# Attention stage: row-maximum and weight transposes moved out of the score slots into a turn of the transposed-score PSUM ring, both evacuated by the scalar engine

A Trainium2 kernel in raw Bass, reviewed for correctness before it was run.

## The reference

~~~python
import numpy as np
import jax
import jax.numpy as jnp
def _softmax(x, axis=-1):
    return jax.nn.softmax(x, axis=axis)
def _gelu(x):
    return jax.nn.gelu(x, approximate=True)
def _silu(x):
    return jax.nn.silu(x)
def _sigmoid(x):
    return jax.nn.sigmoid(x)
def _layernorm(x, axis=-1, eps=1e-05):
    m = jnp.mean(x, axis=axis, keepdims=True)
    v = jnp.var(x, axis=axis, keepdims=True)
    return (x - m) / jnp.sqrt(v + eps)
def _scatter_add(tgt, idx, src, axis=0):
    return tgt.at[idx].add(src)
def _segment_sum(src, seg, n):
    return jax.ops.segment_sum(src, seg, n)
kernel_name = 'mk_xattn_ffn_d1_seqx_r4_aff8f9'
def setup_inputs(seed: int=0):
    np.random.seed(seed)
    _w = jnp.asarray
    def _rec_inputs():
        import jax
        import jax.numpy as jnp
        _rk = jax.random.key(seed)
        x = 7.22e-05 + 1 * jax.random.normal(jax.random.fold_in(_rk, 1), (4, 512, 512), jnp.float32)
        _lenS = 512 - jax.random.randint(jax.random.fold_in(_rk, 7), (4,), 0, max(1, 512 // 4) + 1, jnp.int32)
        _lenS2 = 512 - jax.random.randint(jax.random.fold_in(_rk, 8), (4,), 0, max(1, 512 // 4) + 1, jnp.int32)
        _ctx_1024P = jax.random.normal(jax.random.fold_in(_rk, 11), (4, 16, 256), jnp.float32)
        _ctx_1024c = jax.random.dirichlet(jax.random.fold_in(_rk, 511), 0.3 * jnp.ones((16,), jnp.float32), (4, 512))
        _ctx_1024t = jnp.einsum('bsk,bkd->bsd', _ctx_1024c, _ctx_1024P)
        _ctx_1024t = _ctx_1024t * jax.lax.rsqrt(jnp.mean(jnp.square(_ctx_1024t)) + 1e-12) * 0.953939
        ctx_1024 = -1.39393e-06 + 0.999914 * (_ctx_1024t + 0.3 * jax.random.normal(jax.random.fold_in(_rk, 611), (4, 512, 256), jnp.float32))
        fside_BxSx2_0 = jax.random.uniform(jax.random.fold_in(_rk, 12), (4, 512, 2), jnp.float32, 0.0, 0.999707)
        return (x, ctx_1024, fside_BxSx2_0)
    x, ctx_1024, fside_BxSx2_0 = _rec_inputs()
    def _L0_xattn_setup():
        import jax, jax.numpy as jnp
        import numpy as np
        DIM = 512
        CTX_DIM = 256
        N_HEADS = 32
        HEAD_DIM = DIM // N_HEADS
        POS_DIM = 2
        B, N, CTXN = (2, 512, 512)
        ROPE_BASE = 10000.0
        def apply_axial_rope(x, pos):
            b, n, h, d = x.shape
            p = pos.shape[-1]
            dpa = d // p
            half = dpa // 2
            freqs = ROPE_BASE ** (-jnp.arange(half, dtype=x.dtype) / half)
            ang = pos[..., :, None] * freqs
            cos = jnp.cos(ang)[:, :, None, :, :]
            sin = jnp.sin(ang)[:, :, None, :, :]
            xr = x.reshape(b, n, h, p, half, 2)
            x1, x2 = (xr[..., 0], xr[..., 1])
            out = jnp.stack([x1 * cos - x2 * sin, x1 * sin + x2 * cos], axis=-1)
            return out.reshape(b, n, h, d)
        key = jax.random.key(seed)
        ks = jax.random.split(key, 8)
        x = jax.random.normal(ks[0], (B, N, DIM), jnp.float32)
        ctx = jax.random.normal(ks[1], (B, CTXN, CTX_DIM), jnp.float32)
        pos_map = jax.random.uniform(ks[2], (B, N, POS_DIM), jnp.float32)
        ctx_pos_map = jax.random.uniform(ks[3], (B, CTXN, POS_DIM), jnp.float32)
        Wq = jax.random.normal(ks[4], (DIM, DIM), jnp.float32) / np.sqrt(DIM)
        Wkv = jax.random.normal(ks[5], (CTX_DIM, 2 * DIM), jnp.float32) / np.sqrt(CTX_DIM)
        Wout = jax.random.normal(ks[6], (DIM, DIM), jnp.float32) / np.sqrt(DIM)
        bout = jnp.zeros((DIM,), jnp.float32)
        return {'x': x, 'ctx': ctx, 'pos_map': pos_map, 'ctx_pos_map': ctx_pos_map, 'Wq': Wq, 'Wkv': Wkv, 'Wout': Wout, 'bout': bout}
    _L0_xattn_all = _L0_xattn_setup()
    _L0_xattn_in = {k: v for k, v in _L0_xattn_all.items() if k in ('Wq', 'Wkv', 'Wout', 'bout')}
    del _L0_xattn_all
    def _L0_ffn_setup():
        import jax, jax.numpy as jnp
        import numpy as np
        EPS = 1e-06
        Q_B = 128.0
        def layer_norm(x):
            mean = jnp.mean(x, axis=-1, keepdims=True)
            var = jnp.var(x, axis=-1, keepdims=True)
            return (x - mean) / jnp.sqrt(var + EPS)
        def absmax_quant(x):
            gamma = jnp.max(jnp.abs(x), axis=-1, keepdims=True)
            x_hat = jnp.clip(x * Q_B / gamma, -Q_B + EPS, Q_B - EPS)
            return x_hat * gamma / Q_B
        def ternarize_weights(w):
            gamma = jnp.mean(jnp.abs(w))
            return jnp.sign(jnp.round(w / (gamma + EPS))) * gamma
        def bitlinear(x, w):
            xn = layer_norm(x)
            x_hat = xn + jax.lax.stop_gradient(absmax_quant(xn) - xn)
            w_hat = w + jax.lax.stop_gradient(ternarize_weights(w) - w)
            return jnp.einsum('bsd,od->bso', x_hat, w_hat)
        key = jax.random.key(seed)
        k1, k2, k3 = jax.random.split(key, 3)
        B, S, D = (4, 512, 512)
        x = jax.random.normal(k1, (B, S, D), dtype=jnp.float32)
        w_fc = jax.random.normal(k2, (4 * D, D), dtype=jnp.float32) / np.sqrt(D)
        w_proj = jax.random.normal(k3, (D, 4 * D), dtype=jnp.float32) / np.sqrt(4 * D)
        return {'x': x, 'w_fc': w_fc, 'w_proj': w_proj}
    _L0_ffn_all = _L0_ffn_setup()
    _L0_ffn_in = {k: v for k, v in _L0_ffn_all.items() if k in ('w_fc', 'w_proj')}
    del _L0_ffn_all
    return {'x': x, 'ctx_1024': ctx_1024, 'fside_BxSx2_0': fside_BxSx2_0, 'L0_xattn_Wq': _L0_xattn_in['Wq'], 'L0_xattn_Wkv': _L0_xattn_in['Wkv'], 'L0_xattn_Wout': _L0_xattn_in['Wout'], 'L0_xattn_bout': _L0_xattn_in['bout'], 'L0_ffn_w_fc': _L0_ffn_in['w_fc'], 'L0_ffn_w_proj': _L0_ffn_in['w_proj']}
def reference(x, ctx_1024, fside_BxSx2_0, L0_xattn_Wq, L0_xattn_Wkv, L0_xattn_Wout, L0_xattn_bout, L0_ffn_w_fc, L0_ffn_w_proj):
    import jax
    import jax.numpy as jnp
    def _L0_xattn_ref(x, ctx, pos_map, ctx_pos_map, Wq, Wkv, Wout, bout):
        import jax, jax.numpy as jnp
        import numpy as np
        DIM = 512
        CTX_DIM = 256
        N_HEADS = 32
        HEAD_DIM = DIM // N_HEADS
        POS_DIM = 2
        B, N, CTXN = (2, 512, 512)
        ROPE_BASE = 10000.0
        def apply_axial_rope(x, pos):
            b, n, h, d = x.shape
            p = pos.shape[-1]
            dpa = d // p
            half = dpa // 2
            freqs = ROPE_BASE ** (-jnp.arange(half, dtype=x.dtype) / half)
            ang = pos[..., :, None] * freqs
            cos = jnp.cos(ang)[:, :, None, :, :]
            sin = jnp.sin(ang)[:, :, None, :, :]
            xr = x.reshape(b, n, h, p, half, 2)
            x1, x2 = (xr[..., 0], xr[..., 1])
            out = jnp.stack([x1 * cos - x2 * sin, x1 * sin + x2 * cos], axis=-1)
            return out.reshape(b, n, h, d)
        b, n, _ = x.shape
        ctx_n = ctx.shape[1]
        q = (x @ Wq).reshape(b, n, N_HEADS, HEAD_DIM)
        k, v = jnp.split(ctx @ Wkv, 2, axis=-1)
        k = k.reshape(b, ctx_n, N_HEADS, HEAD_DIM)
        v = v.reshape(b, ctx_n, N_HEADS, HEAD_DIM)
        q = apply_axial_rope(q, pos_map)
        k = apply_axial_rope(k, ctx_pos_map)
        scale = 1.0 / np.sqrt(HEAD_DIM).astype(np.float32)
        logits = jnp.einsum('bqhd,bkhd->bhqk', q, k) * scale
        w = jax.nn.softmax(logits, axis=-1)
        attn = jnp.einsum('bhqk,bkhd->bqhd', w, v)
        attn = attn.reshape(b, n, N_HEADS * HEAD_DIM)
        return attn @ Wout + bout
    def _L0_ffn_ref(x, w_fc, w_proj):
        import jax, jax.numpy as jnp
        import numpy as np
        EPS = 1e-06
        Q_B = 128.0
        def layer_norm(x):
            mean = jnp.mean(x, axis=-1, keepdims=True)
            var = jnp.var(x, axis=-1, keepdims=True)
            return (x - mean) / jnp.sqrt(var + EPS)
        def absmax_quant(x):
            gamma = jnp.max(jnp.abs(x), axis=-1, keepdims=True)
            x_hat = jnp.clip(x * Q_B / gamma, -Q_B + EPS, Q_B - EPS)
            return x_hat * gamma / Q_B
        def ternarize_weights(w):
            gamma = jnp.mean(jnp.abs(w))
            return jnp.sign(jnp.round(w / (gamma + EPS))) * gamma
        def bitlinear(x, w):
            xn = layer_norm(x)
            x_hat = xn + jax.lax.stop_gradient(absmax_quant(xn) - xn)
            w_hat = w + jax.lax.stop_gradient(ternarize_weights(w) - w)
            return jnp.einsum('bsd,od->bso', x_hat, w_hat)
        h = bitlinear(x, w_fc)
        h = jax.nn.gelu(h, approximate=False)
        return bitlinear(h, w_proj)
    x = x + _L0_xattn_ref(_layernorm(x, axis=-1), ctx_1024, fside_BxSx2_0, fside_BxSx2_0, L0_xattn_Wq, L0_xattn_Wkv, L0_xattn_Wout, L0_xattn_bout)
    x = x + _L0_ffn_ref(_layernorm(x, axis=-1), L0_ffn_w_fc, L0_ffn_w_proj)
    return x
_drawn_inputs = setup_inputs
def setup_inputs(seed=0):
    import zlib
    import numpy as np
    out = dict(_drawn_inputs(seed))
    spreads = {'L0_xattn_bout': (0.0, 0.1)}
    factors = {}
    for name, (base, spread) in spreads.items():
        noise = np.random.default_rng([zlib.crc32(name.encode()), seed]).standard_normal(out[name].shape)
        drawn = base * np.exp(spread * noise) if base else spread * noise
        out[name] = jnp.asarray(drawn.astype(out[name].dtype))
    for name, factor in factors.items():
        out[name] = (out[name] * factor).astype(out[name].dtype)
    return out
~~~

## The kernel before

This version passed the check below.

Parts that the change does not touch are left out, as marked.

~~~python
import math
from contextlib import ExitStack
import concourse.bass as bass
from concourse import mybir
F32 = mybir.dt.float32
BF16 = mybir.dt.bfloat16
F16 = mybir.dt.float16
ACT = mybir.ActivationFunctionType
ALU = mybir.AluOpType
AX = mybir.AxisListType
P = 128
BATCH, SEQ, DIM, CTX = 4, 512, 512, 256
HEADS, HEAD = 32, 16
FFN = 4 * DIM
ROWS = BATCH * SEQ
TILES = ROWS // P
CHUNKS = SEQ // P
KX, KC = DIM // P, CTX // P
KF = FFN // P
GH = 4
HG = HEADS // GH
GROUPS = BATCH * HG
GW = GH * HEAD
PARTS = 3
STACK = 6 * HEAD
AXES, FREQS = 2, 4
ANGLES = AXES * FREQS
LN_EPS, FFN_EPS = 1e-5, 1e-6
Q_B = 128.0
ROUNDER = 1.5 * 2.0 ** 23
TWO_PI_HIGH = 6.28125
TWO_PI_LOW = 2 * math.pi - TWO_PI_HIGH
PI_BELOW = 3.1415925
TURN = 4
class At:
# ... lines 36 to 47 left out
    def slot(self, m):
        return self.k % m
def run_steps(eng, count, later, head, step):
    for s in range(head):
        step(At(0, s))
# ... lines 53 to 58 left out
def need(eng, semaphore, value):
    if not isinstance(value, int) or value > 0:
        eng.wait_ge(semaphore, value)
def need_apart(eng, semaphore, value, over):
    if not isinstance(value, int) or value > 0:
        eng.wait_ge(semaphore, value).then_inc(over, 1)
def allocators(nc, stack, stage):
    def sb(name, shape, dt):
        return stack.enter_context(nc.sbuf_tensor(f"{stage}_{name}", shape, dt))
    def pb(name, shape, dt):
        return stack.enter_context(nc.psum_tensor(f"{stage}_{name}", shape, dt))
    def sem(name):
        return stack.enter_context(nc.semaphore(f"{stage}_{name}"))
    return sb, pb, sem
def project(nc, x, ctx, pos, wq, wkv, w_fc, w_proj, ident, spare, v_all, gammas, limits, q_parts, k_parts):
    with ExitStack() as stack:
# ... lines 75 to 135 left out
        PAIR_STORES = 16 * 2 * 2 * PARTS
        START = 1
        waited = sem("waited")
        block = stack.enter_context(nc.Block())
        @block.sync
# ... lines 141 to 186 left out
        def _(pe):
            def turn_inputs(at):
                r = at.slot(2)
                pe.wait_ge(ctx_loaded[at.slot(TURN)], at.quad * 16 + 16)
                need(pe, ctxT_saved, at.n)
                for k in range(KC):
                    mm = nc.tensor.transpose(ctxT_bank[:, k * P:(k + 1) * P],
                                             ctx_sb[:, at.slot(TURN), k * P:(k + 1) * P], ident[:])
                mm.then_inc(ctx_turned, 1)
                pe.wait_ge(xn_ready, at.n + 1)
                need(pe, xT_saved, at.n)
                for k in range(KX):
                    mm = nc.tensor.transpose(xT_bank[:, k * P:(k + 1) * P], xn[:, r, k * P:(k + 1) * P], ident[:])
                mm.then_inc(x_turned, 1)
            def product(out, lhs, rhs, blocks, done):
                for k in range(blocks):
                    mm = nc.tensor.matmul(out, lhs[:, k * P:(k + 1) * P], rhs[:, k, :],
                                          start=(k == 0), stop=(k == blocks - 1))
                mm.then_inc(done, 1)
            def project_kv(at):
                r = at.slot(2)
# ... lines 208 to 216 left out
            def turn_rotated(at):
                for s in range(2):
                    pe.wait_ge(summed[s], at.n + 1)
                    need(pe, rest_done[s], at.n)
                    for k in range(KX):
                        mm = nc.tensor.transpose(turned_bank[s][:, k * P:(k + 1) * P],
                                                 rotated[s][:, k * P:(k + 1) * P], ident[:])
                    mm.then_inc(turned[s], 1)
            pe.wait_ge(w_ordered, 2)
            pe.wait_ge(w_loaded["wv"], 16)
# ... lines 227 to 237 left out
            pe.wait_ge(ones_ready, 1)
            nc.tensor.matmul(ctxT_bank[:, 0:2], ones[:], abs_sum[:], start=True, stop=True).then_inc(total_ready, 1)
        @block.vector
        def _(dve):
# ... lines 242 to 285 left out
            def statistics(at):
                r = at.slot(2)
                dve.wait_ge(x_loaded[at.slot(TURN)], at.quad * 16 + 16)
                dve.bn_stats(stats[:, r], x_sb[:, at.slot(TURN)]).then_inc(stats_done, 1)
                need_apart(dve, stats_done, at.n + 1, waited)
                need_apart(dve, xn_ready, at.n - 1, waited)
                dve.bn_aggr(moments[:, r], stats[:, r]).then_inc(stats_ready, 1)
            def normalise(at):
# ... lines 294 to 339 left out
        def _(act):
# ... lines 341 to 343 left out
            def order_weights():
                order = lambda t, k: t.rearrange("p k (g h d) -> p (k g) d h", h=GH, d=HEAD)
                plain = lambda t: t.rearrange("p k (g d h) -> p (k g) d h", h=GH, d=HEAD)
                act.wait_ge(w_loaded["wk"], 16)
                nc.scalar.copy(plain(wk_sb[:]), order(wk_raw, KC)).then_inc(w_ordered, 1)
                act.wait_ge(w_loaded["wq"], 16)
                nc.scalar.copy(plain(wq_sb[:]), order(w_raw, KX)).then_inc(w_ordered, 1)
            def save_inputs(at):
                r = at.slot(2)
                act.wait_ge(ctx_turned, at.n + 1)
                need(act, v_projected, at.n - 1)
                nc.scalar.copy(ctxT[:, r], ctxT_bank).then_inc(ctxT_saved, 1)
                act.wait_ge(x_turned, at.n + 1)
                need(act, projected[1], at.n - 1)
                nc.scalar.copy(xT[:, r], xT_bank).then_inc(xT_saved, 1)
            def save_v(at):
                need_apart(act, v_projected, at.n + 1, waited)
                out = v_all[:].rearrange("p (b g) c e -> p b c g e", b=BATCH)[:, at.quad, at.slot(CHUNKS)]
                nc.scalar.copy(out, v_bank.rearrange("p (g e) -> p g e", g=HG)).then_inc(v_saved, 1)
            def first_two(at, s):
                pair = at.slot(4) // 2
# ... lines 365 to 371 left out
            def sum_pieces(at):
                act.wait_ge(piece_loaded[at.slot(TURN)], at.quad * 32 + 32)
                for w in range(2):
                    nc.scalar.activation(ffn_abs[:, w], ffn_piece[:, at.slot(TURN), w], ACT.Abs,
# ... lines 376 to 384 left out
            def step(at):
# ... lines 386 to 393 left out
                if at.back(4).within(TILES):
                    sum_pieces(at.back(4))
            run_steps(act, TILES, 4, 5, step)
        @block.gpsimd
        def _(pool):
            def spread(at):
                r = at.slot(2)
                need_apart(pool, stats_ready, at.n + 1, waited)
                need_apart(pool, xn_ready, at.n - 1, waited)
                pool.tensor_scalar(rstd[:, r, 0:1], moments[:, r, 1:2], LN_EPS, None, ALU.add).then_inc(power_ready, 1)
                pool.wait_ge(power_ready, at.n + 2)
# ... lines 405 to 417 left out
            for pair in range(2):
                pool.sem_inc(parts_stored[pair], START)
            def step(at):
                if at.within(TILES):
                    spread(at)
                if at.back(3).within(TILES):
                    sum_products(at.back(3), 0)
                if at.back(4).within(TILES):
                    last_part(at.back(4), 0)
                    last_part(at.back(4), 1)
                if at.back(3).within(TILES):
                    sum_products(at.back(3), 1)
            run_steps(pool, TILES, 4, 5, step)
def attend(nc, w_fc, w_proj, identb, ident16, limits, v_all, q_parts, k_parts, o_all, wT):
    with ExitStack() as stack:
        sb, pb, sem = allocators(nc, stack, "attend")
        q_stack = sb("q_stack", [P, TURN, GH, SEQ], BF16)
        k_stack = sb("k_stack", [P, TURN, GH, SEQ], BF16)
        probs = sb("probs", [P, CHUNKS, GH, SEQ], F32)
        v_ones = sb("v_ones", [P, 2, CHUNKS, GH, 2 * HEAD], F32)
        maxima = sb("maxima", [P, 2, GH * CHUNKS], F32)
        neg_max = sb("neg_max", [P, 2, GH * CHUNKS], F32)
        max_parts = sb("max_parts", [P, 2, 2 * GH * CHUNKS], BF16)
        max_rows = sb("max_rows", [2 * GH * CHUNKS, 2, P], BF16)
        raw = sb("raw", [P, 2, DIM], F32)
        below = sb("below", [P, DIM], F16)
        ternary = sb("ternary", [P, 2, DIM], F16)
        banks = pb("banks", [P, 8, SEQ], F32)
        score_slot = [banks[:, 0:2], banks[:, 2:4]]
        PV_BANK = banks[:, 7]
        ST_BANK = [4 + k % 3 for k in range(14)] + [5, 6]
        ST_BEFORE = [max(j for j in range(k - 16, k) if ST_BANK[j % 16] == ST_BANK[k]) for k in range(16)]
        STACK_LOADS = 16 * 7
        stacks_loaded = [sem(f"stacks_loaded_{i}") for i in range(TURN)]
        max_loaded = [sem(f"max_loaded_{i}") for i in range(TURN)]
        ones_ready, v_staged = sem("ones_ready"), sem("v_staged")
        scores_ready, scores_read = sem("scores_ready"), sem("scores_read")
        neg_ready, high_ready, split_ready = sem("neg_ready"), sem("high_ready"), sem("split_ready")
        st_ready, exp_done = sem("st_ready"), sem("exp_done")
        pv_done, o_saved = sem("pv_done"), sem("o_saved")
        raw_loaded = [sem(f"raw_loaded_{i}") for i in range(2)]
        cut, ternary_ready, weight_turned, weight_saved = (
            sem("cut"), sem("ternary_ready"), sem("weight_turned"), sem("weight_saved"))
        weight_bank = score_slot[0][:, 1, 0:DIM // 2].bitcast(F16)
        def score_use(at, j):
            if at.looped or at.n > 0:
                return at.n * 9 - 1 + j + (j >= 3)
            return j
        def turn_use(at):
            return at.n * 9 + 11 - (3 if not at.looped and at.n == GROUPS - 1 else 0)
        waited = sem("waited")
        block = stack.enter_context(nc.Block())
        @block.sync
        def _(sp):
            def load_stacks(at):
                slot = at.slot(TURN)
                need(sp, st_ready, (at.n - TURN + 1) * 16)
                for stack_sb, where, runs in (
                    (q_stack, q_parts, ((0, 0, 3), (3, 0, 2), (5, 0, 1))),
                    (k_stack, k_parts, ((0, 1, 1), (1, 0, 1), (2, 0, 1), (3, 0, 3))),
                ):
                    src = where[at.n].rearrange("t (d h) c -> (t d) (h c)", h=GH)
                    for to, part, count in runs:
                        sp.dma_start(
                            stack_sb[to * HEAD:(to + count) * HEAD, slot].rearrange("p h c -> p (h c)"),
                            src[part * HEAD:(part + count) * HEAD],
                        ).then_inc(stacks_loaded[slot], 16)
            def load_max(at):
                sp.wait_ge(scores_read, turn_use(at) + 1)
                sp.dma_start(
                    q_stack[STACK:STACK + 2, at.slot(TURN)].rearrange("p h (c q) -> p (h c) q", c=CHUNKS),
                    max_rows[:, at.slot(2)],
                ).then_inc(max_loaded[at.slot(TURN)], 16)
            def load_weight(at):
                half = at.slot(TURN) // 2
                need(sp, ternary_ready, at.n - 1)
                if at.slot(2) == 0:
                    sp.dma_start(raw[:, 0], w_fc.rearrange("(i h p) d -> h i p d", h=2, p=P)[half, at.quad]
                                 ).then_inc(raw_loaded[0], 16)
                else:
                    sp.dma_start(raw[:, 1].rearrange("p (r c) -> p r c", r=2),
                                 w_proj.rearrange("(h r p) (i c) -> h i p r c", h=2, p=P, c=2 * P)[half, at.quad]
                                 ).then_inc(raw_loaded[1], 16)
            def step(at):
                if at.within(GROUPS):
                    load_stacks(at)
                    load_weight(at)
                if at.back(2).within(GROUPS):
                    load_max(at.back(2))
            run_steps(sp, GROUPS, 3, 4, step)
        @block.tensor
        def _(pe):
            def scores(at, j):
                head, slot = j // 2, at.slot(TURN)
                if j == 0:
                    pe.wait_ge(stacks_loaded[slot], at.quad * STACK_LOADS + STACK_LOADS)
                need(pe, scores_read, score_use(at, j) - (2 if j == 3 and (at.looped or at.n > 0) else 1))
                if j == 4:
                    need(pe, weight_saved, at.n)
                for i in range(2):
                    c = j % 2 * 2 + i
                    mm = nc.tensor.matmul(score_slot[j % 2][:, i],
                                          q_stack[0:STACK, slot, head, c * P:(c + 1) * P],
                                          k_stack[0:STACK, slot, head, :], start=True, stop=True)
                mm.then_inc(scores_ready, 1)
            def turn_max(at):
                pe.wait_ge(split_ready, at.n + 1)
                need(pe, scores_read, turn_use(at))
                out = score_slot[0][0:2 * GH * CHUNKS, 0, 0:P // 2].bitcast(BF16)
                nc.tensor.transpose(out, max_parts[:, at.slot(2)], identb[:]).then_inc(scores_ready, 1)
            def turn_weight(at):
                pe.wait_ge(ternary_ready, at.n + 1)
                for i in range(4):
                    mm = nc.tensor.transpose(weight_bank[:, i * P:(i + 1) * P],
                                             ternary[:, at.slot(2), i * P:(i + 1) * P], ident16[:])
                mm.then_inc(weight_turned, 1)
            def scores_turned(at, k):
                c, head, slot = k // GH, k % GH, at.slot(TURN)
                if k == 0:
                    if not at.looped:
                        pe.wait_ge(ones_ready, 2)
                    pe.wait_ge(max_loaded[slot], at.quad * 16 + 16)
                need(pe, exp_done, at.n * 16 + ST_BEFORE[k] + 1)
                nc.tensor.matmul(banks[:, ST_BANK[k]], k_stack[0:STACK + 2, slot, head, c * P:(c + 1) * P],
                                 q_stack[0:STACK + 2, slot, head, :], start=True, stop=True).then_inc(st_ready, 1)
            def weigh_v(at, c):
                pe.wait_ge(exp_done, at.n * 16 + GH * (c + 1))
                if c == 0:
                    pe.wait_ge(v_staged, at.n + 1)
                    need(pe, o_saved, at.n)
                for j in range(GH):
                    mm = nc.tensor.matmul(PV_BANK[32 * j:32 * j + 32], v_ones[:, at.slot(2), c, j, :],
                                          probs[:, c, j, :], start=(c == 0), stop=(c == CHUNKS - 1))
                mm.then_inc(pv_done, 1)
            def step(at):
                turned, before = at.back(2), at.back(3)
                for c in range(CHUNKS):
                    if turned.within(GROUPS):
                        scores_turned(turned, 4 * c)
                        scores_turned(turned, 4 * c + 1)
                    if at.within(GROUPS):
                        scores(at, 2 * c)
                    if c == 0 and before.within(GROUPS):
                        weigh_v(before, CHUNKS - 1)
                    if c > 0 and turned.within(GROUPS):
                        weigh_v(turned, c - 1)
                    if turned.within(GROUPS):
                        scores_turned(turned, 4 * c + 2)
                        scores_turned(turned, 4 * c + 3)
                    if c == 1 and at.back(1).within(GROUPS):
                        turn_max(at.back(1))
                        turn_weight(at.back(1))
                    if at.within(GROUPS):
                        scores(at, 2 * c + 1)
            run_steps(pe, GROUPS, 3, 4, step)
        @block.vector
        def _(dve):
            def row_maxima(at, j):
                dve.wait_ge(scores_ready, score_use(at, j) + 1)
                if j == 0:
                    need(dve, split_ready, at.n - 1)
                dve.tensor_reduce(maxima[:, at.slot(2), 2 * j:2 * j + 2], score_slot[j % 2],
                                  AX.X, ALU.max).then_inc(scores_read, 1)
            def save_turned(at):
                dve.wait_ge(scores_ready, turn_use(at) + 1)
                last = at.back(2)
                if last.looped or last.n >= 0:
                    dve.wait_ge(max_loaded[last.slot(TURN)], last.quad * 16 + 16)
                dve.tensor_copy(max_rows[:, at.slot(2)],
                                score_slot[0][0:2 * GH * CHUNKS, 0, 0:P // 2].bitcast(BF16)
                                ).then_inc(scores_read, 1)
            def step(at):
                for j in range(2 * GH):
                    if j == 3 and at.back(1).within(GROUPS):
                        save_turned(at.back(1))
                    if at.within(GROUPS):
                        row_maxima(at, j)
            run_steps(dve, GROUPS, 3, 4, step)
        @block.scalar
        def _(act):
            def exponentials(at, k):
                c, head = k // GH, k % GH
                act.wait_ge(st_ready, at.n * 16 + k + 1)
                if head == 0:
                    need(act, pv_done, (at.n - 1) * CHUNKS + c + 1)
                nc.scalar.activation(probs[:, c, head, :], banks[:, ST_BANK[k]], ACT.Exp,
                                     scale=1 / math.sqrt(HEAD)).then_inc(exp_done, 1)
            def save_sums(at):
                need_apart(act, pv_done, (at.n + 1) * CHUNKS, waited)
                nc.scalar.copy(o_all[:, at.n], PV_BANK).then_inc(o_saved, 1)
            def save_weight(at):
                need_apart(act, weight_turned, at.n + 1, waited)
                nc.scalar.copy(wT[:, at.n], weight_bank).then_inc(weight_saved, 1)
            def step(at):
                for k in range(16):
                    if at.back(2).within(GROUPS):
                        exponentials(at.back(2), k)
                    if k == 1 and at.back(3).within(GROUPS):
                        save_sums(at.back(3))
                    if k == 6 and at.back(1).within(GROUPS):
                        save_weight(at.back(1))
            run_steps(act, GROUPS, 3, 4, step)
        @block.gpsimd
        def _(pool):
            def stage_v(at):
                need(pool, pv_done, (at.n - 1) * CHUNKS)
                pool.tensor_copy(v_ones[:, at.slot(2), :, :, 0:HEAD],
                                 v_all[:, at.n].rearrange("p c (h d) -> p c h d", h=GH)).then_inc(v_staged, 1)
            def split_maxima(at):
                r, half = at.slot(2), GH * CHUNKS
                need_apart(pool, scores_read, score_use(at, 7) + 1, waited)
                pool.tensor_scalar(neg_max[:, r], maxima[:, r], -1.0, None, ALU.mult).then_inc(neg_ready, 1)
                need_apart(pool, neg_ready, at.n + 1, waited)
                if at.looped or at.n >= 2:
                    need_apart(pool, scores_ready, turn_use(at.back(2)) + 1, waited)
                pool.tensor_scalar(max_parts[:, r, 0:half], neg_max[:, r], 1.0, None, ALU.mult
                                   ).then_inc(high_ready, 1)
                pool.wait_ge(high_ready, at.n + 1)
                pool.tensor_tensor(max_parts[:, r, half:2 * half], neg_max[:, r], max_parts[:, r, 0:half],
                                   ALU.subtract).then_inc(split_ready, 1)
            def ternarise(at):
                w = at.slot(2)
                need_apart(pool, raw_loaded[w], at.use_of_two * 16, waited)
                need_apart(pool, ternary_ready, at.n, waited)
                pool.tensor_scalar(below[:], raw[:, w], limits[:, 1, w:w + 1], None, ALU.is_lt).then_inc(cut, 1)
                need_apart(pool, weight_turned, at.n - 1, waited)
                pool.tensor_scalar(ternary[:, w], raw[:, w], limits[:, 0, w:w + 1], None, ALU.is_gt).then_inc(cut, 1)
                pool.wait_ge(cut, at.n * 2 + 2)
                pool.tensor_tensor(ternary[:, w], ternary[:, w], below[:], ALU.subtract).then_inc(ternary_ready, 1)
            pool.memset(v_ones[:], 1.0).then_inc(ones_ready, 1)
            pool.wait_ge(ones_ready, 1)
            pool.memset(k_stack[STACK:STACK + 2].bitcast(mybir.dt.uint32), 0x3F803F80).then_inc(ones_ready, 1)
            pool.wait_ge(ones_ready, 2)
            def step(at):
                if at.back(1).within(GROUPS):
                    stage_v(at.back(1))
                if at.within(GROUPS):
                    ternarise(at)
                    split_maxima(at)
            run_steps(pool, GROUPS, 2, 4, step)
def mix(nc, x, wout, bout, ident, ident16, o_all, gammas, x1, uT, row_scale):
    with ExitStack() as stack:
        sb, pb, sem = allocators(nc, stack, "mix")
        x_in = sb("x_in", [P, TURN, DIM], F32)
        o_in = sb("o_in", [P, 2, HG, P], F32)
        wout_sb = sb("wout_sb", [P, KX, DIM], F32)
        bout_sb = sb("bout_sb", [P, DIM], F32)
        x_bias = sb("x_bias", [P, 2, DIM], F32)
        inverse = sb("inverse", [P, HEADS], F32)
        attn = sb("attn", [P, 2, DIM], F32)
        attnT = sb("attnT", [P, 2, DIM], F32)
        stats = sb("stats", [P, 6], F32)
        moments = sb("moments", [P, 2, 2], F32)
        powers = sb("powers", [P, 2, 6], F32)
        gamma_128 = sb("gamma_128", [P, 1], F32)
        half_power = sb("half_power", [P, 1], F32)
        centred = sb("centred", [P, DIM], F32)
        absmax = sb("absmax", [P, 4], F32)
        u = sb("u", [P, DIM], F32)
        u_parts = sb("u_parts", [P, 2, 2, DIM], F16)
        banks = pb("banks", [P, 8, DIM], F32)
        rows_bank, attnT_bank, y_bank, uT_bank = banks[:, 0:2], banks[:, 2], banks[:, 3], banks[:, 4].bitcast(F16)
        x_in_loaded = [sem(f"x_in_loaded_{i}") for i in range(TURN)]
        o_in_loaded = [sem(f"o_in_loaded_{i}") for i in range(2)]
# ... lines 682 to 687 left out
        quant_step, u_step, u_ready, u_turned, uT_saved = (
            sem("quant_step"), sem("u_step"), sem("u_ready"), sem("u_turned"), sem("uT_saved"))
        waited = sem("waited")
        block = stack.enter_context(nc.Block())
        @block.sync
        def _(sp):
# ... lines 694 to 696 left out
            def load(at):
                need(sp, x_bias_ready, at.n - TURN + 1)
                sp.dma_start(x_in[:, at.slot(TURN)], x_rows[at.n]).then_inc(x_in_loaded[at.slot(TURN)], 16)
                need(sp, rows_ready, at.n - 1)
                c = at.slot(CHUNKS)
                sp.dma_start(o_in[:, at.slot(2)],
                             o_all[:].rearrange("p (b g) q -> p b g q", b=BATCH)[:, at.quad, :, c * P:(c + 1) * P]
                             ).then_inc(o_in_loaded[at.slot(2)], 16)
            load(At(0, 0))
            sp.dma_start(wout_sb[:], wout.rearrange("(k p) n -> p k n", p=P)).then_inc(wout_loaded, 16)
            for s in range(1, TURN):
                load(At(0, s))
            run_steps(sp, TILES - TURN, 0, 0, lambda at: load(at.back(-TURN)))
        @block.tensor
        def _(pe):
            def turn_sums(at):
                need(pe, attn_ready, at.n)
                pe.wait_ge(o_in_loaded[at.slot(2)], at.use_of_two * 16)
                for g in range(HG):
                    mm = nc.tensor.transpose(rows_bank[:, g // 4, g % 4 * P:(g % 4 + 1) * P],
                                             o_in[:, at.slot(2), g, :], ident[:])
                mm.then_inc(rows_ready, 1)
            def turn_attn(at):
                pe.wait_ge(attn_ready, at.n + 1)
                need(pe, attnT_saved, at.n)
                for k in range(KX):
                    mm = nc.tensor.transpose(attnT_bank[:, k * P:(k + 1) * P],
                                             attn[:, at.slot(2), k * P:(k + 1) * P], ident[:])
                mm.then_inc(attn_turned, 1)
            def project_out(at):
                pe.wait_ge(attnT_saved, at.n + 1)
                need(pe, x1_ready, at.n)
                for k in range(KX):
                    mm = nc.tensor.matmul(y_bank, attnT[:, at.slot(2), k * P:(k + 1) * P], wout_sb[:, k, :],
                                          start=(k == 0), stop=(k == KX - 1))
                mm.then_inc(y_ready, 1)
            def turn_u(at):
                pe.wait_ge(u_ready, at.n + 1)
                need(pe, uT_saved, at.n)
                for part in range(2):
                    for k in range(KX):
                        i = part * KX + k
                        mm = nc.tensor.transpose(uT_bank[:, i * P:(i + 1) * P],
                                                 u_parts[:, at.slot(2), part, k * P:(k + 1) * P], ident16[:])
                mm.then_inc(u_turned, 1)
            pe.wait_ge(wout_loaded, 16)
            def step(at):
# ... lines 744 to 753 left out
        def _(dve):
# ... lines 755 to 763 left out
            def add_residual(at):
                dve.wait_ge(y_ready, at.n + 1)
                dve.wait_ge(x_bias_ready, at.n + 1)
                dve.tensor_tensor(x1[:, at.n], y_bank, x_bias[:, at.slot(2)], ALU.add).then_inc(x1_ready, 1)
                need_apart(dve, x1_ready, at.n + 1, waited)
                dve.bn_stats(stats[:], x1[:, at.n]).then_inc(stats_done, 1)
                need_apart(dve, stats_done, at.n + 1, waited)
                need_apart(dve, scale_ready, at.n - 1, waited)
                dve.bn_aggr(moments[:, at.slot(2)], stats[:]).then_inc(stats_ready, 1)
            def quantise(at):
# ... lines 774 to 787 left out
                dve.wait_ge(quant_step, steps + 5)
                dve.tensor_scalar(u[:], centred[:], absmax[:, 2:3], Q_B, ALU.mult, ALU.min).then_inc(u_step, 1)
                dve.scalar_tensor_tensor(row_scale[:, at.n], absmax[:, 0:1], absmax[:, 3:4], gamma_128[:],
                                         ALU.mult, ALU.mult).then_inc(scale_ready, 1)
                need(dve, u_turned, at.n - 1)
                dve.wait_ge(u_step, at.n * 2 + 1)
                dve.tensor_scalar(u_parts[:, r, 0], u[:], -Q_B, None, ALU.max).then_inc(u_step, 1)
                dve.wait_ge(u_step, at.n * 2 + 2)
                dve.scalar_tensor_tensor(u_parts[:, r, 1], u[:], -Q_B, u_parts[:, r, 0], ALU.max, ALU.subtract
# ... lines 797 to 807 left out
        def _(act):
            def save_attn(at):
                act.wait_ge(attn_turned, at.n + 1)
                need(act, y_ready, at.n - 1)
                nc.scalar.copy(attnT[:, at.slot(2)], attnT_bank).then_inc(attnT_saved, 1)
            def save_u(at):
                need_apart(act, u_turned, at.n + 1, waited)
                nc.scalar.copy(uT[:, at.n], uT_bank).then_inc(uT_saved, 1)
            def step(at):
                if at.back(1).within(TILES):
# ... lines 818 to 822 left out
        def _(pool):
            def add_bias(at):
                pool.wait_ge(x_in_loaded[at.slot(TURN)], at.quad * 16 + 16)
                need(pool, x1_ready, at.n - 1)
                pool.tensor_tensor(x_bias[:, at.slot(2)], x_in[:, at.slot(TURN)], bout_sb[:], ALU.add
                                   ).then_inc(x_bias_ready, 1)
            def spread(at):
# ... lines 830 to 832 left out
                def then(ins):
                    count[0] += 1
                    ins.then_inc(spread_step, 1)
                    need_apart(pool, spread_step, at.n * 6 + count[0], waited)
                need_apart(pool, stats_ready, at.n + 1, waited)
                need_apart(pool, scale_ready, at.n - 1, waited)
                then(pool.tensor_scalar(now(0), moments[:, r, 1:2], LN_EPS, None, ALU.add))
                then(pool.tensor_tensor(now(1), now(0), half_power[:], ALU.pow))
# ... lines 841 to 854 left out
def ffn(nc, ident16, o_all, uT, row_scale, gammas, x1, wT, out):
    with ExitStack() as stack:
# ... lines 857 to 879 left out
        QUARTERS = FFN // DIM
        waited = sem("waited")
        block = stack.enter_context(nc.Block())
        @block.sync
# ... lines 884 to 892 left out
        def _(pe):
            def expand(at, o):
                need(pe, h_ready, (at.n - 1) * QUARTERS + o + 1)
                for k in range(KX):
                    for part in range(2):
                        mm = nc.tensor.matmul(banks[:, o], uT[:, at.n, (part * KX + k) * P:(part * KX + k + 1) * P],
                                              fcT[:, k, o],
                                              start=(k + part == 0), stop=(k == KX - 1 and part == 1))
                mm.then_inc(fc_ready, 1)
            def turn_h(at, j):
                if j == 0:
                    pe.wait_ge(parts_ready, at.n + 1)
                need(pe, hT_saved, at.n * 4 + j - 1)
                for i in range(8):
                    first = (j % 2 * 8 + i) * P
                    mm = nc.tensor.transpose(banks[:, 4 + j % 2].bitcast(F16)[:, i * P:(i + 1) * P],
                                             h_parts[:, at.slot(2), j // 2, first:first + P], ident16[:])
                mm.then_inc(h_turned, 1)
            def contract(at):
                pe.wait_ge(hT_saved, at.n * 4 + 4)
                need(pe, y_ready, at.n - 1)
                for k in range(KF):
                    for part in range(2):
                        mm = nc.tensor.matmul(banks[:, 6 + at.slot(2)],
                                              hT[:, at.slot(2), part * 2 + k // 8, k % 8, :], projT[:, k // 2, k % 2],
                                              start=(k + part == 0), stop=(k == KF - 1 and part == 1))
                mm.then_inc(proj_ready, 1)
            def step(at):
                before = at.back(2)
# ... lines 922 to 932 left out
        def _(act):
            def activate(at, o):
                need_apart(act, fc_ready, at.n * QUARTERS + o + 1, waited)
                if o == 0:
                    need_apart(act, parts_ready, at.n - 1, waited)
                nc.scalar.activation(h[:, at.slot(2), o * DIM:(o + 1) * DIM], banks[:, o], ACT.Gelu,
                                     scale=row_scale[:, at.n]).then_inc(h_ready, 1)
            def save_turned(at, j):
                act.wait_ge(h_turned, at.n * 4 + j + 1)
                need(act, proj_ready, at.n - 1)
                nc.scalar.copy(hT[:, at.slot(2), j].rearrange("p k r -> p (k r)"),
                               banks[:, 4 + j % 2].bitcast(F16)).then_inc(hT_saved, 1)
            def step(at):
                before = at.back(2)
# ... lines 947 to 955 left out
        def _(dve):
            def statistics(at):
                r = at.slot(2)
                for o in range(QUARTERS):
                    dve.wait_ge(h_ready, at.n * QUARTERS + o + 1)
                    dve.bn_stats(stats[:, o], h[:, r, o * DIM:(o + 1) * DIM]).then_inc(stats_done, 1)
                need_apart(dve, stats_done, at.n * QUARTERS + QUARTERS, waited)
                dve.bn_aggr(moments[:, r], stats[:].rearrange("p o s -> p (o s)")).then_inc(stats_ready, 1)
            def quantise(at):
# ... lines 965 to 978 left out
                dve.wait_ge(quant_step, steps + 5)
                dve.tensor_scalar(now, now, absmax[:, 2:3], Q_B, ALU.mult, ALU.min).then_inc(quant_step, 1)
                dve.scalar_tensor_tensor(out_scale[:, at.slot(TURN)], absmax[:, 0:1], absmax[:, 3:4], gamma_128[:],
                                         ALU.mult, ALU.mult).then_inc(scale_ready, 1)
                need(dve, h_turned, (at.n - 1) * 4)
                dve.wait_ge(quant_step, steps + 6)
                dve.tensor_scalar(h_parts[:, r, 0], now, -Q_B, None, ALU.max).then_inc(quant_step, 1)
                dve.wait_ge(quant_step, steps + 7)
                dve.scalar_tensor_tensor(h_parts[:, r, 1], now, -Q_B, h_parts[:, r, 0], ALU.max, ALU.subtract
# ... lines 988 to 1007 left out
        def _(pool):
            def spread(at):
                r = at.slot(2)
                need_apart(pool, stats_ready, at.n + 1, waited)
                need_apart(pool, scale_ready, at.n - 1, waited)
                pool.tensor_scalar(powers[:, r, 0:1], moments[:, r, 1:2], FFN_EPS, None, ALU.add
                                   ).then_inc(eps_added, 1)
# ... lines 1015 to 1020 left out
def xattn_ffn(nc, x, ctx, pos, wq, wkv, wout, bout, w_fc, w_proj, out):
    q_parts = nc.dram_tensor("q_parts", [GROUPS, PARTS, GW, SEQ], BF16).ap()
    k_parts = nc.dram_tensor("k_parts", [GROUPS, PARTS, GW, SEQ], BF16).ap()
    with ExitStack() as stack:
# ... lines 1025 to 1037 left out
        with ExitStack() as attention:
# ... lines 1039 to 1043 left out
            with nc.sbuf_tensor("v_all", [P, GROUPS, CHUNKS, GW], F32) as v_all:
# ... lines 1045 to 1051 left out
_INS = ["x", "ctx_1024", "fside_BxSx2_0", "L0_xattn_Wq", "L0_xattn_Wkv", "L0_xattn_Wout", "L0_xattn_bout",
        "L0_ffn_w_fc", "L0_ffn_w_proj"]
_OUTS = [((BATCH, SEQ, DIM), "float32")]
def kernel(**inputs):
# ... lines 1056 to 1061 left out
    for name in _INS:
        a = _np.ascontiguousarray(inputs[name])
        arrays[f"in_{name}_dram"] = a
        args.append(nc.dram_tensor(f"in_{name}_dram", a.shape, _mybir.dt.from_np(a.dtype), kind="ExternalInput").ap())
    for i, (shape, dtype) in enumerate(_OUTS):
        dt = _mybir.dt.from_np(_np.dtype(dtype))
        args.append(nc.dram_tensor(f"out_{i}_dram", shape, dt, kind="ExternalOutput").ap())
# ... lines 1069 to 1073 left out
~~~

## The change

The change frees the two score slots from anything but scores. The transposes of the row maxima and of the ternary weight now share one PSUM bank, which takes the ninth turn of a 17-turn ring over banks 4 to 6. The scalar engine saves both results halfway through its exponentials, so the vector engine is left with row maxima only. Score semaphores then count a plain eight per group, and the special-case counts `score_use` and `turn_use` go away.

~~~diff
--- before.py
+++ after.py
@@ -444,10 +444,15 @@
         ternary = sb("ternary", [P, 2, DIM], F16)
         banks = pb("banks", [P, 8, SEQ], F32)
         score_slot = [banks[:, 0:2], banks[:, 2:4]]
         PV_BANK = banks[:, 7]
-        ST_BANK = [4 + k % 3 for k in range(14)] + [5, 6]
+        HALFWAY = 8
+        RING = [4 + i % 3 for i in range(15)] + [5, 6]
+        TURN_BANK = RING[HALFWAY]
+        ST_BANK = RING[:HALFWAY] + RING[HALFWAY + 1:]
         ST_BEFORE = [max(j for j in range(k - 16, k) if ST_BANK[j % 16] == ST_BANK[k]) for k in range(16)]
+        BEFORE_TURN = max(k for k in range(HALFWAY) if ST_BANK[k] == TURN_BANK)
+        AFTER_TURN = min(k for k in range(HALFWAY, 16) if ST_BANK[k] == TURN_BANK)
         STACK_LOADS = 16 * 7
         stacks_loaded = [sem(f"stacks_loaded_{i}") for i in range(TURN)]
         max_loaded = [sem(f"max_loaded_{i}") for i in range(TURN)]
         ones_ready, v_staged = sem("ones_ready"), sem("v_staged")
@@ -455,17 +460,12 @@
         neg_ready, high_ready, split_ready = sem("neg_ready"), sem("high_ready"), sem("split_ready")
         st_ready, exp_done = sem("st_ready"), sem("exp_done")
         pv_done, o_saved = sem("pv_done"), sem("o_saved")
         raw_loaded = [sem(f"raw_loaded_{i}") for i in range(2)]
-        cut, ternary_ready, weight_turned, weight_saved = (
-            sem("cut"), sem("ternary_ready"), sem("weight_turned"), sem("weight_saved"))
-        weight_bank = score_slot[0][:, 1, 0:DIM // 2].bitcast(F16)
-        def score_use(at, j):
-            if at.looped or at.n > 0:
-                return at.n * 9 - 1 + j + (j >= 3)
-            return j
-        def turn_use(at):
-            return at.n * 9 + 11 - (3 if not at.looped and at.n == GROUPS - 1 else 0)
+        cut, ternary_ready = sem("cut"), sem("ternary_ready")
+        both_turned, max_saved, weight_saved = sem("both_turned"), sem("max_saved"), sem("weight_saved")
+        max_bank = banks[0:2 * GH * CHUNKS, TURN_BANK, 0:P // 2].bitcast(BF16)
+        weight_bank = banks[:, TURN_BANK, P // 2:P // 2 + DIM // 2].bitcast(F16)
         waited = sem("waited")
         block = stack.enter_context(nc.Block())
         @block.sync
         def _(sp):
@@ -482,9 +482,9 @@
                             stack_sb[to * HEAD:(to + count) * HEAD, slot].rearrange("p h c -> p (h c)"),
                             src[part * HEAD:(part + count) * HEAD],
                         ).then_inc(stacks_loaded[slot], 16)
             def load_max(at):
-                sp.wait_ge(scores_read, turn_use(at) + 1)
+                sp.wait_ge(max_saved, at.n + 1)
                 sp.dma_start(
                     q_stack[STACK:STACK + 2, at.slot(TURN)].rearrange("p h (c q) -> p (h c) q", c=CHUNKS),
                     max_rows[:, at.slot(2)],
                 ).then_inc(max_loaded[at.slot(TURN)], 16)
@@ -510,35 +510,37 @@
             def scores(at, j):
                 head, slot = j // 2, at.slot(TURN)
                 if j == 0:
                     pe.wait_ge(stacks_loaded[slot], at.quad * STACK_LOADS + STACK_LOADS)
-                need(pe, scores_read, score_use(at, j) - (2 if j == 3 and (at.looped or at.n > 0) else 1))
-                if j == 4:
-                    need(pe, weight_saved, at.n)
+                need(pe, scores_read, at.n * 2 * GH + j - 1)
                 for i in range(2):
                     c = j % 2 * 2 + i
                     mm = nc.tensor.matmul(score_slot[j % 2][:, i],
                                           q_stack[0:STACK, slot, head, c * P:(c + 1) * P],
                                           k_stack[0:STACK, slot, head, :], start=True, stop=True)
                 mm.then_inc(scores_ready, 1)
-            def turn_max(at):
+            def turn_both(at):
                 pe.wait_ge(split_ready, at.n + 1)
-                need(pe, scores_read, turn_use(at))
-                out = score_slot[0][0:2 * GH * CHUNKS, 0, 0:P // 2].bitcast(BF16)
-                nc.tensor.transpose(out, max_parts[:, at.slot(2)], identb[:]).then_inc(scores_ready, 1)
-            def turn_weight(at):
+                if at.looped or at.n > 0:
+                    pe.wait_ge(exp_done, (at.n - 1) * 16 + BEFORE_TURN + 1)
+                nc.tensor.transpose(max_bank, max_parts[:, at.slot(2)], identb[:])
                 pe.wait_ge(ternary_ready, at.n + 1)
                 for i in range(4):
                     mm = nc.tensor.transpose(weight_bank[:, i * P:(i + 1) * P],
                                              ternary[:, at.slot(2), i * P:(i + 1) * P], ident16[:])
-                mm.then_inc(weight_turned, 1)
+                mm.then_inc(both_turned, 1)
             def scores_turned(at, k):
                 c, head, slot = k // GH, k % GH, at.slot(TURN)
                 if k == 0:
                     if not at.looped:
                         pe.wait_ge(ones_ready, 2)
                     pe.wait_ge(max_loaded[slot], at.quad * 16 + 16)
-                need(pe, exp_done, at.n * 16 + ST_BEFORE[k] + 1)
+                if k != AFTER_TURN:
+                    need(pe, exp_done, at.n * 16 + ST_BEFORE[k] + 1)
+                elif at.looped or at.n < GROUPS - 1:
+                    pe.wait_ge(weight_saved, at.n + 2)
+                else:
+                    pe.wait_ge(exp_done, at.n * 16 + BEFORE_TURN + 1)
                 nc.tensor.matmul(banks[:, ST_BANK[k]], k_stack[0:STACK + 2, slot, head, c * P:(c + 1) * P],
                                  q_stack[0:STACK + 2, slot, head, :], start=True, stop=True).then_inc(st_ready, 1)
             def weigh_v(at, c):
                 pe.wait_ge(exp_done, at.n * 16 + GH * (c + 1))
@@ -563,37 +565,26 @@
                         weigh_v(turned, c - 1)
                     if turned.within(GROUPS):
                         scores_turned(turned, 4 * c + 2)
                         scores_turned(turned, 4 * c + 3)
-                    if c == 1 and at.back(1).within(GROUPS):
-                        turn_max(at.back(1))
-                        turn_weight(at.back(1))
                     if at.within(GROUPS):
                         scores(at, 2 * c + 1)
+                    if c == 1 and at.back(1).within(GROUPS):
+                        turn_both(at.back(1))
             run_steps(pe, GROUPS, 3, 4, step)
         @block.vector
         def _(dve):
             def row_maxima(at, j):
-                dve.wait_ge(scores_ready, score_use(at, j) + 1)
+                dve.wait_ge(scores_ready, at.n * 2 * GH + j + 1)
                 if j == 0:
                     need(dve, split_ready, at.n - 1)
                 dve.tensor_reduce(maxima[:, at.slot(2), 2 * j:2 * j + 2], score_slot[j % 2],
                                   AX.X, ALU.max).then_inc(scores_read, 1)
-            def save_turned(at):
-                dve.wait_ge(scores_ready, turn_use(at) + 1)
-                last = at.back(2)
-                if last.looped or last.n >= 0:
-                    dve.wait_ge(max_loaded[last.slot(TURN)], last.quad * 16 + 16)
-                dve.tensor_copy(max_rows[:, at.slot(2)],
-                                score_slot[0][0:2 * GH * CHUNKS, 0, 0:P // 2].bitcast(BF16)
-                                ).then_inc(scores_read, 1)
             def step(at):
                 for j in range(2 * GH):
-                    if j == 3 and at.back(1).within(GROUPS):
-                        save_turned(at.back(1))
                     if at.within(GROUPS):
                         row_maxima(at, j)
-            run_steps(dve, GROUPS, 3, 4, step)
+            run_steps(dve, GROUPS, 0, 4, step)
         @block.scalar
         def _(act):
             def exponentials(at, k):
                 c, head = k // GH, k % GH
@@ -604,19 +595,23 @@
                                      scale=1 / math.sqrt(HEAD)).then_inc(exp_done, 1)
             def save_sums(at):
                 need_apart(act, pv_done, (at.n + 1) * CHUNKS, waited)
                 nc.scalar.copy(o_all[:, at.n], PV_BANK).then_inc(o_saved, 1)
-            def save_weight(at):
-                need_apart(act, weight_turned, at.n + 1, waited)
+            def save_both(at):
+                need_apart(act, both_turned, at.n + 1, waited)
+                last = at.back(2)
+                if last.looped or last.n >= 0:
+                    act.wait_ge(max_loaded[last.slot(TURN)], last.quad * 16 + 16)
+                nc.scalar.copy(max_rows[:, at.slot(2)], max_bank).then_inc(max_saved, 1)
                 nc.scalar.copy(wT[:, at.n], weight_bank).then_inc(weight_saved, 1)
             def step(at):
                 for k in range(16):
                     if at.back(2).within(GROUPS):
                         exponentials(at.back(2), k)
                     if k == 1 and at.back(3).within(GROUPS):
                         save_sums(at.back(3))
-                    if k == 6 and at.back(1).within(GROUPS):
-                        save_weight(at.back(1))
+                    if k == HALFWAY - 1 and at.back(1).within(GROUPS):
+                        save_both(at.back(1))
             run_steps(act, GROUPS, 3, 4, step)
         @block.gpsimd
         def _(pool):
             def stage_v(at):
@@ -624,13 +619,13 @@
                 pool.tensor_copy(v_ones[:, at.slot(2), :, :, 0:HEAD],
                                  v_all[:, at.n].rearrange("p c (h d) -> p c h d", h=GH)).then_inc(v_staged, 1)
             def split_maxima(at):
                 r, half = at.slot(2), GH * CHUNKS
-                need_apart(pool, scores_read, score_use(at, 7) + 1, waited)
+                need_apart(pool, scores_read, (at.n + 1) * 2 * GH, waited)
                 pool.tensor_scalar(neg_max[:, r], maxima[:, r], -1.0, None, ALU.mult).then_inc(neg_ready, 1)
                 need_apart(pool, neg_ready, at.n + 1, waited)
                 if at.looped or at.n >= 2:
-                    need_apart(pool, scores_ready, turn_use(at.back(2)) + 1, waited)
+                    need_apart(pool, both_turned, at.n - 1, waited)
                 pool.tensor_scalar(max_parts[:, r, 0:half], neg_max[:, r], 1.0, None, ALU.mult
                                    ).then_inc(high_ready, 1)
                 pool.wait_ge(high_ready, at.n + 1)
                 pool.tensor_tensor(max_parts[:, r, half:2 * half], neg_max[:, r], max_parts[:, r, 0:half],
@@ -639,9 +634,9 @@
                 w = at.slot(2)
                 need_apart(pool, raw_loaded[w], at.use_of_two * 16, waited)
                 need_apart(pool, ternary_ready, at.n, waited)
                 pool.tensor_scalar(below[:], raw[:, w], limits[:, 1, w:w + 1], None, ALU.is_lt).then_inc(cut, 1)
-                need_apart(pool, weight_turned, at.n - 1, waited)
+                need_apart(pool, both_turned, at.n - 1, waited)
                 pool.tensor_scalar(ternary[:, w], raw[:, w], limits[:, 0, w:w + 1], None, ALU.is_gt).then_inc(cut, 1)
                 pool.wait_ge(cut, at.n * 2 + 2)
                 pool.tensor_tensor(ternary[:, w], ternary[:, w], below[:], ALU.subtract).then_inc(ternary_ready, 1)
             pool.memset(v_ones[:], 1.0).then_inc(ones_ready, 1)
~~~

## The check

The check is the build for the chip, then a run in the instruction-level simulator with its race detector on. The run must end, and the outputs must be finite and agree with the reference within bounds. The ways it can end:

A. it passes
B. a data race: two accesses to the same memory (SBUF, PSUM or DRAM) that nothing orders, a PSUM bank conflict among them
C. a semaphore race: a wait that different increments can meet, or an increment or clear that is not ordered with a wait and can change what the wait sees
D. deadlock or hang: instructions wait on each other for ever, whether the build finds the cycle, the simulator stops, or the run times out
E. NaN or inf turns up in an output or on the way
F. wrong values: finite, but they differ from the reference by more than the check allows
G. a read of memory that was never written or still holds another tile's data, or an access out of bounds
H. the build refuses the kernel: no space, an operand or instruction that the hardware rules do not allow, or a check of the builder such as low-precision accumulation
I. the chip stops the program with an error

## The review, before the run

**Ring layout.** `RING` has 17 entries and `TURN_BANK = RING[8]` is bank 6. `ST_BANK` becomes 4,5,6,4,5,6,4,5,4,5,6,4,5,6,5,6. `BEFORE_TURN` is 5 and `AFTER_TURN` is 10. `ST_BEFORE` is -5,-2,-1,0,1,2,3,4,6,7,5,8,9,10,12,13.

**Bank 6, steady state (step m).** PE issues k=0..7 of group m-2, then `turn_both(m-1)`.
- `turn_both` waits `exp_done >= (m-2)*16+6`, the read of k=5. This is right.
- ACT saves both halves after exponential 7.
- k=10 waits `weight_saved >= at.n + 2` = m, which is exactly the save of m-1.
- The next step's k=2 needs the last exponential of the previous group, and k=10 has already ordered it after the weight copy. Safe.

**Bank 6, last trip.** For group 31 no `turn_both` is left, and k=10 falls back to `exp_done >= 31*16+6`. Safe.

**Bank 6, first trip: least trust.**
- In step 1 PE runs `turn_both(0)` while `turned` is group -1. No k=10 exists in that step, so nothing on PE waits for `weight_saved >= 1` there.
- In step 2 the first write to bank 6 is `scores_turned(0, 2)`. Its wait is `need(pe, exp_done, at.n * 16 + ST_BEFORE[k] + 1)` = 0 - 1 + 1 = 0, and `need` drops a zero.
- PE's earlier waits in step 2 are `ones_ready`, `max_loaded[0] >= 16`, `stacks_loaded[2]` and `scores_read >= 15`.
- Only `max_loaded` leads back to ACT. It comes from `load_max(0)`, which waits `max_saved >= 1`, and that is incremented by the first copy in `save_both`.
- The second copy, `nc.scalar.copy(wT[:, at.n], weight_bank)`, is issued after it and signals only `weight_saved`.
- `scores_read`, the stack loads, `split_ready` and `ternary_ready` come from DVE, SP and Pool. None of these waits for that copy.
- So PE's 512-column write of bank 6 and ACT's read of columns 64..319 of the same bank for group 0 have no ordering path. The first `weight_saved` wait is k=10 of step 2, and the first `exp_done` wait is k=3. Both come after k=2.
- In time, a DMA of about 2 µs (Trainium skill, DMA page) separates the max copy from k=0, so the copy has probably finished and the values would be right. That is timing, not a semaphore, and a race detector that follows ordering should report it.

**Bank space.** `max_bank` uses columns 0..63 and `weight_bank` 64..319 of 512, so they do not overlap. The transposes overwrite and never accumulate, and k=10 starts with `start=True`. The last transpose's `both_turned` covers the earlier ones, since PE completes in order.

**Score slots.** Use u = 8n+j waits `scores_read >= u-1`, which is the read of u-2 in the same slot. DVE waits u+1, and parity holds across groups. Pool waits `(at.n + 1) * 2 * GH`. Safe.

**max_rows.** ACT rewrites slot n%2 after `max_loaded` of group n-2. `load_max` waits `max_saved >= n+1`. Safe.

**max_parts and ternary.** Pool waits `both_turned >= n-1`, which is the transpose of n-2. Safe.

**Deadlock.** `turn_both(m-1)` needs Pool's step m-1 and ACT's exponential k=5 of group m-2. ACT reaches `save_both` once k=7 has been issued, and that precedes `turn_both` on PE. `max_loaded` of m-3 belongs to SP step m-1. No cycle.

**Semaphores.** Each changed semaphore has one producer, and each `max_loaded` slot has one DMA in flight. DVE needs no tail now, so `later` = 0 fits.

**Dtypes and numerics.** The same transposes and copies run as before. ACT reads bf16 and fp16 from PSUM at aligned addresses. No change in values is expected.

Chances: A 17, B 74, C 2, D 3, E 0, F 1, G 1, H 2, I 0.

Forecast: B.

## The result

The version failed with a data race.

~~~text
PsumBankConflict: PSUM bank conflict (core 0): PE WRITE(attend_banks) and the earlier Activation READ(attend_banks) both use PSUM bank 6, partitions 0-31, and nothing orders them: the earlier instruction is Activation instruction #150 and engine PE is only synchronized with Activation instructions through #149. Two engines may not access one 2048-byte PSUM bank within the same 32-partition quadrant at the same time, reads included and whether or not their bytes overlap (here partitions 0-127 on Activation and 0-127 on PE): the bank is one single-ported RAM per partition and the hardware does not arbitrate. On trn2 the NEFF runs to completion and NRT reports TRAINIUM_NC_ERROR_TYPE_PSUM_COLLISION (NRT_EXEC_COMPLETED_WITH_ERR, code 1004), a colliding read can return corrupted data and a colliding Activation or DVE write is mostly dropped; measured for every pairing of a PE write, an Activation read or write and a DVE read or write in one block, clean across quadrants and across banks. Order the two with a semaphore wait, or put them on different banks. (neuron-cc's scheduler fences such pairs, in a pass concourse does not run; Tile serializes the accesses to each PSUM bank.)
Prior Instruction I-3279 : ACT TensorCopy out=[dt.float16@kept_wT_set:[[16384, 128], [1, 512]]] in=[dt.float16@attend_banks_set+6272:[[8192, 128], [1, 512]]]  update:S[attend_weight_saved]++1
Current Instruction I-2147 :  PE Matmult out=[dt.float32@attend_banks_set+3072:[[4096, 128], [1, 512]]] in=[dt.bfloat16@attend_q_stack_set+1024:[[8192, 98], [1, 512]], dt.bfloat16@attend_k_stack_set+1024:[[8192, 98], [1, 128]]] start_tensor_calc=True stop_tensor_calc=True tile_size=(128, 128) tile_position=(0, 0)  update:S[attend_st_ready]++1
~~~

## The repair

A later version passed the same check. Against the failing version:

~~~diff
--- before.py
+++ after.py
@@ -528,19 +528,21 @@
                     mm = nc.tensor.transpose(weight_bank[:, i * P:(i + 1) * P],
                                              ternary[:, at.slot(2), i * P:(i + 1) * P], ident16[:])
                 mm.then_inc(both_turned, 1)
             def scores_turned(at, k):
                 c, head, slot = k // GH, k % GH, at.slot(TURN)
                 if k == 0:
                     if not at.looped:
                         pe.wait_ge(ones_ready, 2)
                     pe.wait_ge(max_loaded[slot], at.quad * 16 + 16)
-                if k != AFTER_TURN:
+                if not at.looped and at.n == 0 and k == ST_BANK.index(TURN_BANK):
+                    pe.wait_ge(weight_saved, 1)
+                elif k != AFTER_TURN:
                     need(pe, exp_done, at.n * 16 + ST_BEFORE[k] + 1)
                 elif at.looped or at.n < GROUPS - 1:
                     pe.wait_ge(weight_saved, at.n + 2)
                 else:
                     pe.wait_ge(exp_done, at.n * 16 + BEFORE_TURN + 1)
                 nc.tensor.matmul(banks[:, ST_BANK[k]], k_stack[0:STACK + 2, slot, head, c * P:(c + 1) * P],
                                  q_stack[0:STACK + 2, slot, head, :], start=True, stop=True).then_inc(st_ready, 1)
             def weigh_v(at, c):
                 pe.wait_ge(exp_done, at.n * 16 + GH * (c + 1))
~~~

## Why

**Where the bank changes hands.** The change gives bank 6 a second tenant. `TURN_BANK = RING[HALFWAY]` is `RING[8]`, and 4 + 8 % 3 = 6. PE transposes the row maxima and the weight into it, and ACT reads both back in `save_both` with two copies:
- `nc.scalar.copy(max_rows[:, at.slot(2)], max_bank).then_inc(max_saved, 1)`
- `nc.scalar.copy(wT[:, at.n], weight_bank).then_inc(weight_saved, 1)`

PE must not write bank 6 with scores until the second copy has finished. The only wait on `weight_saved` is at `AFTER_TURN`, which is k=10: `pe.wait_ge(weight_saved, at.n + 2)`.

**Why that wait is missing on the first trip.** `turn_both` for group 0 runs in step 1, and so does its save. In step 1 `turned` is group -1, so no k=10 is issued. The next PE write to bank 6 is k=2 of group 0, in step 2.

Its guard is `need(pe, exp_done, at.n * 16 + ST_BEFORE[k] + 1)`. `ST_BANK[15]` is 6, so `ST_BEFORE[2]` is -1. The value is 0 - 1 + 1 = 0, and `need` emits nothing for zero. The first wait on `exp_done` is at k=3, and the first on `weight_saved` is at k=10.

**How the message follows.** The offsets identify both instructions.
- The PE write is at fp32 element 3072, which is 6 × 512, the start of bank 6. Its operands start at element 1024 of the stacks, which is slot 0, head 2, column block 0, so k=2. That slot's first tenant is group 0.
- The ACT read is at fp16 element 6272 = 6 × 1024 + 128, which is `weight_bank`. Its output starts at element 0 of `wT`, so it is group 0.

PE does have a path back to ACT. Before k=0 it waits on `max_loaded`, whose DMA waits `sp.wait_ge(max_saved, at.n + 1)`, which the first copy raises. In code order the first copy comes immediately before the second. This fits "only synchronized with Activation instructions through #149", with #150 being the weight copy.

**Later trips are ordered.** For group n ≥ 1, k=10 of the previous step waits for the save. In addition, k=2 waits `exp_done >= 16n`, which ACT reaches only after that save.

**The repair.** It adds one branch, for group 0 outside the loop, at `k == ST_BANK.index(TURN_BANK)`, which is k=2: `pe.wait_ge(weight_saved, 1)`. `weight_saved` rises when the weight copy completes, so PE's write now follows the read. The branch replaces a wait that was zero, so no ordering is lost.

It cannot block. The save needs `both_turned`, which PE raises in step 1, before this wait in step 2. The branch is a cure, because it adds the missing order.

The change from `if k != AFTER_TURN` to `elif` only chains the branches. Nothing else differs between the two versions, so the rest of the ring and of the counts met the check as they stood.

**What is not settled.** The check shows missing order. No run shown tells whether the two accesses would overlap in time.

## On a chip

The code leaves the two accesses unordered, and the Trainium skill's page "PSUM — Partial Sum Buffer" and the tool message both say that a PE write overlapping an ACT read in one bank and quadrant ends with status 1004 and can corrupt the read. A DMA with a fixed cost of about 2 µs by the Trainium skill's page "DMA: Bandwidth & Descriptors" (fitted there on the gpsimd path, while this one is issued from `sync`) stands between the max copy and the first transposed scores, so the weight copy would probably have finished by then. Whether a collision would in fact occur is not run.

## The review in hindsight

The review named the exact pair and the right letter. What decided it was treating the first trip separately from the steady state: it saw that step 1 issues no k=10, then put numbers into the guard of k=2, "0 - 1 + 1 = 0, and `need` drops a zero".

It then listed every other wait PE performs before that write and followed `max_loaded` back to ACT. It found that this path ends at the first copy in `save_both`, not the second. The message says the same with "only synchronized with Activation instructions through #149". It also kept apart the likely timing, which a DMA probably makes harmless, and the missing order, which is what the check tests. No real flaw shows in the steps that carried the forecast.

## What to carry to other kernels

When a PSUM bank in a ring gains a second user, work out the first trip's waits with numbers: a guard that was rightly zero while the bank had no earlier user can be wrong once the new user touches the bank before it. When one engine reads a bank with two instructions that raise different semaphores, check which of them the next writer's path reaches, because the first does not cover the second. A DMA's length between two accesses is not order. Check for a semaphore path back to every earlier reader of the bank.
